# Macaron block: two spiking feed-forward halves around causal ALiBi attention

A Trainium2 kernel in raw Bass, and a series of changes to it. Each change is traced through the code, then its result is given.

The kernel processes 16 sequences of 512 by 128, each through a layer-normalised spiking feed-forward half, a 16-head causal attention with ALiBi biases, and a second feed-forward half. Every engine but SyncE runs a `head` that prepares weights and starts the first sequence, then `slot` calls of six beats for each pair of heads, then a `tail`. TensorE writes scores, transposes, value products and side work (projections, normalisation transposes and feed-forward tiles) into eight PSUM banks. ScalarE and VectorE copy results out, many of them as a float32r high half and a low remainder, while GpSimd normalises and squares and SyncE issues the loads, stores and placement copies. Order between and within engines comes from explicit counting semaphores such as `s_wlo`, `s_wtwice` and `s_xhi`, and from each engine's program order.

## The inputs

The reference program's inputs, by name, type and shape:

~~~text
L0_attn_x: float32 [16, 512, 128]
L0_attn_w_qkv: float32 [128, 3072]
L0_attn_w_out: float32 [1024, 128]
L0_attn_b_out: float32 [128]
L0_ffn_W_fc: float32 [512, 128]
L0_ffn_W_proj: float32 [128, 512]
~~~

## The kernel

This version passes the check below. Parts that the changes do not touch are left out, as marked.

~~~python
from contextlib import ExitStack
import concourse.bass as bass
from concourse import mybir
ALU = mybir.AluOpType
ACT = mybir.ActivationFunctionType
F32 = mybir.dt.float32
F32R = mybir.dt.float32r
P = 128
B, N, C = 16, 512, 128
HEADS, DH = 16, 64
F = 4 * C
NT = N // P
FC = F // P
PAIRS = HEADS // 2
INNER = HEADS * DH
SCALE = DH ** -0.5
EPS = 1e-5
BETA, THRESHOLD, STEPS = 0.9, 1.0, 5
SLOPES = [2.0 ** (-0.5 * (h + 1)) for h in range(HEADS)]
MASKED = 3.0e38
TILES = [[(1, 3)], [(1, 2)], [(0, 3)], [(0, 2)], [(1, 1), (0, 1)], [(1, 0), (0, 0)]]
BEATS = len(TILES)
SEG = {hi: n for n, hi in enumerate(x for t in TILES for x in t)}
SEG_TILE = {hi: k for k, t in enumerate(TILES) for hi in t}
WIDTH = [(i + 1) * P for i in range(NT)]
PCOL = [sum(WIDTH[i + 1:]) for i in range(NT)]
PHEAD = sum(WIDTH)
TRUNS = [[(1, 2), (0, 2)], [(1, 1), (1, 3)], [(0, 1), (0, 3)], [(1, 0)], [(0, 0)]]
TNEEDS = [max(SEG_TILE[h, i] for h, j in runs for i in range(j, NT)) for runs in TRUNS]
TRING = 8
TBEAT = [[1, 2, 4, 5, 5]] * PAIRS
ATTBEAT = [4] * PAIRS
PVBEAT = [4] * PAIRS
PEORDER = [["DPT", "TPD", "TDP", "PTD", "TPD", "PTD"]] * PAIRS
ACTORDER = [["STAE"] * BEATS] * PAIRS
PVORDER = [0, 1, 2, 3]
PVLAST = [max(PVORDER.index(j) for _, j in runs) for runs in TRUNS]
def place_of(h, j):
    for t, runs in enumerate(TRUNS):
        col = 0
        for hh, jj in runs:
            if (hh, jj) == (h, j):
                return t, col
            col += (NT - jj) * P
SIDE = [
# ... lines 46 to 58 left out
FIRST = [(1, "q"), (1, "k"), (0, "q"), (0, "k")]
# ... lines 60 to 64 left out
def macaron_kernel(nc: bass.Bass, x, w_qkv, w_out, b_out, w_fc, w_proj, out):
    ctx = ExitStack()
    with ctx:
        def sb(name, shape, dt=F32):
            return ctx.enter_context(nc.sbuf_tensor(name, shape, dt))
        def sem(name):
            return ctx.enter_context(nc.semaphore(name))
        banks = [ctx.enter_context(nc.psum_tensor(f"bank{i}", [P, 512], F32)) for i in range(8)]
        score_bank, turn_bank, pv_bank, side_bank = banks[0:3], banks[3:5], banks[5], banks[6:8]
        last_out_bank = side_bank + score_bank[0:2]
        ident = sb("ident", [P, P])
        minus_half = sb("minus_half", [P, NT])
        eps = sb("eps", [P, NT])
        alibi = sb("alibi", [P, HEADS, N])
        wq_hi = sb("wq_hi", [P, INNER], F32R)
        wq_lo = sb("wq_lo", [P, INNER], F32R)
        wk_hi = sb("wk_hi", [P, INNER], F32R)
        wk_lo = sb("wk_lo", [P, INNER], F32R)
        wv_hi = sb("wv_hi", [P, INNER], F32R)
        wv_lo = sb("wv_lo", [P, INNER], F32R)
        wo = sb("wo", [P, PAIRS, C])
        wfc_hi = sb("wfc_hi", [P, F], F32R)
# ... lines 87 to 120 left out
        twice_view = queries[:, 1, :, :, :].rearrange("p h l n -> p (h l n)")
        def weights_twice(kind, low, h):
            return (("qk".index(kind) * 2 + low) * 2 + h) * P
        w_raw = prob[:, :, :, :].rearrange("p a h n -> p (a h n)")[:, 0:3 * INNER]
# ... lines 125 to 130 left out
        s_const, s_const0, s_dist0, s_wT = (sem(n) for n in ("s_const", "s_const0", "s_dist0", "s_wT"))
        s_wfc_hi, s_wfc_lo, s_wproj_out, s_whi, s_wlo, s_alibi = (
            sem(n) for n in ("s_wfc_hi", "s_wfc_lo", "s_wproj_out", "s_whi", "s_wlo", "s_alibi"))
        s_scores, s_biased, s_exp, s_rsum, s_norm = (sem(n) for n in ("s_scores", "s_biased", "s_exp", "s_rsum", "s_norm"))
        s_turned, s_turned_out, s_pv, s_att = (sem(n) for n in ("s_turned", "s_turned_out", "s_pv", "s_att"))
        s_q, s_qhi, s_qlo, s_k, s_khi, s_klo, s_v, s_vals = (
            sem(n) for n in ("s_q", "s_qhi", "s_qlo", "s_k", "s_khi", "s_klo", "s_v", "s_vals"))
        s_fc, s_relu, s_hid, s_y, s_ysb, s_spk = (
            {w: sem(f"{n}{w}") for w in (1, 3)} for n in ("s_fc", "s_relu", "s_hid", "s_y", "s_ysb", "s_spk"))
        s_stats, s_mv, s_ve, s_rstd, s_xn, s_xT, s_xhi, s_xlo = (
            {w: sem(f"{n}{w}") for w in (1, 2, 3)}
            for n in ("s_stats", "s_mv", "s_ve", "s_rstd", "s_xn", "s_xT", "s_xhi", "s_xlo"))
        s_spk_half = [sem("s_spk_first"), sem("s_spk_second")]
        s_block_half = sem("s_block_half")
        s_wvlo, s_wtwice, s_dup, s_dup_hi, s_first = sem("s_wvlo"), sem("s_wtwice"), sem("s_dup"), sem("s_dup_hi"), [sem("s_first0"), sem("s_first1")]
        s_out, s_x1, s_x1b, s_x2, s_x3 = (sem(n) for n in ("s_out", "s_x1", "s_x1b", "s_x2", "s_x3"))
        def wait(eng, semaphore, value):
            if not isinstance(value, int) or value > 0:
                eng.wait_ge(semaphore, value)
        def tile_no(b, p, k):
            return b * (PAIRS * BEATS) + (p * BEATS + k + 1)
        def turn_no(b, p, t):
            return b * (PAIRS * len(TRUNS)) + (p * len(TRUNS) + t + 1)
        def pair_no(b, p):
            return b * PAIRS + (p + 1)
        def qk_no(b, p):
            return b * PAIRS + p
        def twice_no(b, p, h):
            return (b * (PAIRS // 2) + (p + 1) // 2) * (16, 32)[h]
        def keys_no(b, p, h):
            return (b * (PAIRS // 2) + (p + 1) // 2) * (16, 32)[h]
        def pv_no(b, p, n):
            return b * (PAIRS * NT) + (p * NT + n + 1)
        def turn_slot(p, t):
            return (len(TRUNS) * p + t) % TRING
        def score_col(k, n):
            return n * 2 * P
        def v_no(b, q, i):
            return b * PAIRS + (2 * q + i + 1)
        def before(b, p, back):
            return (b, p - back) if p >= back else (b - 1, p - back + PAIRS)
        def exists(b, p):
            return not isinstance(b, int) or (0 <= b < B)
        def freed(kind, i, b, s):
            if kind in "qk":
                p = (s + 1) % PAIRS
                return ((s_qlo if kind == "q" else s_klo), qk_no(b, p)) if qk_no(b, p) > 0 else (s_first[0], 2)
            if kind == "v":
                return s_vals, v_no(b, s // 2, i)
            if kind in ("t1", "t2", "t3"):
                return s_xlo[int(kind[1])], b + 1
            if kind in ("fc1", "fc3"):
                return s_relu[int(kind[2])], b * FC + (i + 1)
            if kind in ("y1", "y3"):
                return s_ysb[int(kind[1])], b * 2 + (i + 1)
            return s_x2, b * NT + (i + 1)
# ... lines 187 to 195 left out
        def att_at(p, par):
            return PAIRS + p if p < 2 and par else p
# ... lines 198 to 208 left out
        def q_first(p):
            return [kind for s, _, kind, _, _ in SIDE if s == (p - 1) % PAIRS and kind in "qk"] == ["q", "k"]
        def side_at(s, k, offsets):
            s, k = (s, k) if k >= 0 else (s - 1, BEATS - 1)
            return [(n, kind, i, off, s) for n, (ss, kk, kind, i, off) in enumerate(SIDE)
                    if (ss, kk) == (s, k) and off in offsets]
        block = ctx.enter_context(nc.Block())
        @block.sync
        def _(sp):
            xt = x.rearrange("b (t p) c -> b p t c", p=P)
            ot = out.rearrange("b (t p) c -> b p t c", p=P)
            def load_x(b, par):
                wait(sp, s_x1, b - 1)
                sp.dma_start(x_in[:, par, :, :], xt[b] if isinstance(b, int) else
                             xt[bass.ds(b, 1)].rearrange("b p t c -> (b p) t c")).then_inc(s_xin[par], 16)
            def store_x(b):
                wait(sp, s_x3, b + 1)
                sp.dma_start(ot[b] if isinstance(b, int) else
                             ot[bass.ds(b, 1)].rearrange("b p t c -> (b p) t c"), x3[:, :, :]).then_inc(s_stored, 16)
            def place(b, p):
                top, low = slice(0, DH), slice(DH, P)
                par = p % 2
                def low_queries():
                    sp.wait_ge(s_qlo, qk_no(b, p))
                    for rows in (top, low):
                        sp.dma_start(queries[rows, par, 1, :, :].bitcast(F32),
                                     queries[low, par, 0, :, :].bitcast(F32)).then_inc(s_twice[par][1], 16)
                def low_keys():
                    sp.wait_ge(s_khi, qk_no(b, p))
                    sp.dma_start(keys[top, par, 1, :].bitcast(F32), keys[low, par, 0, :].bitcast(F32)).then_inc(s_keys[par][1], 16)
                    sp.wait_ge(s_klo, qk_no(b, p))
                    sp.dma_start(keys[low, par, 1, :].bitcast(F32), k_lo[low, :].bitcast(F32)).then_inc(s_keys[par][1], 16)
                def top_queries():
                    sp.wait_ge(s_twice[par][1], twice_no(b, p, 1))
                    sp.dma_start(queries[low, par, 0, :, :].bitcast(F32),
                                 queries[top, par, 0, :, :].bitcast(F32)).then_inc(s_twice[par][0], 16)
                def top_keys():
                    sp.wait_ge(s_keys[par][1], keys_no(b, p, 1))
                    sp.dma_start(keys[low, par, 0, :].bitcast(F32), k_lo[top, :].bitcast(F32)).then_inc(s_keys[par][0], 16)
                if q_first(p):
                    low_queries()
# ... lines 250 to 252 left out
                else:
# ... lines 254 to 256 left out
                    top_queries()
            def slots(b, par, last):
                if last >= 2:
                    load_x(b + 2, par)
# ... lines 261 to 267 left out
            sp.dma_start(proj_raw, w_proj).then_inc(s_wproj, 16)
            sp.dma_start(w_raw, w_qkv).then_inc(s_wqkv, 16)
            sp.dma_start(bias[:, :], b_out.rearrange("(a c) -> a c", a=1).to_broadcast([P, C])).then_inc(s_wo, 16)
            sp.dma_start(wo[:, :, :], w_out.rearrange("(m p) c -> p m c", p=P)).then_inc(s_wo, 16)
            load_x(1, 1)
            slots(0, 0, 2)
# ... lines 274 to 284 left out
        def _(pe):
            def product3(dst, w_hi, w_lo, m_hi, m_lo, low_made=None):
                pe.matmul(dst, w_hi, m_hi, start=True, stop=False)
                pe.matmul(dst, w_lo, m_hi, start=False, stop=False)
                if low_made:
                    pe.wait_ge(*low_made)
                return pe.matmul(dst, w_hi, m_lo, start=False, stop=True)
            def scores(b, p, k, par):
                first, i = TILES[k][0]
                if i == NT - 1 and (b, p) == (0, 0):
                    pe.wait_ge(s_first[first], 2)
                elif i == NT - 1:
                    pe.wait_ge(s_twice[p % 2][first], twice_no(b, p, first))
# ... lines 298 to 333 left out
            def qk_tile(dst, kind, b, p, par):
                if p == 0:
                    pe.wait_ge(s_xhi[2], b + 1)
                hi, lo, done = (wq_hi, wq_lo, s_q) if kind == "q" else (wk_hi, wk_lo, s_k)
                cols = slice(p * P, (p + 1) * P)
                product3(dst, hi[:, cols], lo[:, cols], xa_hi[:, par, :], xa_lo[:, par, :],
                         (s_xlo[2], b + 1) if p == 0 else None).then_inc(done, 1)
            def v_tile(dst, q, i, par):
                for n in range(2):
                    rows = slice((2 * i + n) * P, (2 * i + n + 1) * P)
                    cols = slice(q * 4 * DH, (q + 1) * 4 * DH)
                    mm = product3(dst[:, n * 4 * DH:(n + 1) * 4 * DH], xa_hi[:, par, rows], xa_lo[:, par, rows],
                                  wv_hi[:, cols], wv_lo[:, cols])
                mm.then_inc(s_v, 1)
            def norm_turn(dst, w, b):
                pe.wait_ge(s_xn[w], b + 1)
                for t in range(NT):
                    mm = pe.transpose(dst[:, t * P:(t + 1) * P], xn[:, t, :], ident[:, :])
                mm.then_inc(s_xT[w], 1)
            def fc_tile(dst, w, i, b):
                if i == 0:
                    pe.wait_ge(s_xhi[w], b + 1)
                rows = slice(i * P, (i + 1) * P)
                product3(dst, wfc_hi[:, rows], wfc_lo[:, rows], xf_hi[:, :], xf_lo[:, :],
                         (s_xlo[w], b + 1) if i == 0 else None).then_inc(s_fc[w], 1)
            def y_tile(dst, w, half, b):
                for i in range(FC):
# ... lines 361 to 366 left out
            def out_tile(dst, t, b, par):
                pe.wait_ge(s_att, pair_no(b, PAIRS - 1))
                for m in range(PAIRS):
                    mm = pe.matmul(dst[:, 0:C], attT[:, att_at(m, par), t * P:(t + 1) * P], wo[:, m, :],
                                   start=(m == 0), stop=(m == PAIRS - 1))
                mm.then_inc(s_out, 1)
            def last_out(t, pairs, par):
                for m in pairs:
                    mm = pe.matmul(last_out_bank[t][:, 0:C], attT[:, att_at(m, par), t * P:(t + 1) * P], wo[:, m, :],
                                   start=(m == 0), stop=(m == PAIRS - 1), skip_group_check=True)
                if pairs[-1] == PAIRS - 1:
                    mm.then_inc(s_out, 1)
            def side(n, kind, i, off, b, s, par, last):
                if last:
                    wait(pe, *last)
                dst = side_bank[n % 2][:, :]
                b, par = b + off, (par + off) % 2
                if kind in "qk":
                    qk_tile(dst, kind, b, (s + 1) % PAIRS, par)
                elif kind == "v":
                    v_tile(dst, s // 2, i, par)
                elif kind in ("t1", "t2", "t3"):
                    norm_turn(dst, int(kind[1]), b)
                elif kind in ("fc1", "fc3"):
                    fc_tile(dst, int(kind[2]), i, b)
                elif kind in ("y1", "y3"):
                    y_tile(dst, int(kind[1]), i, b)
                else:
                    out_tile(dst, i, b, par)
            first_bank = side_bank + turn_bank
            def keep_warm(count):
                for _ in range(count):
                    pe.matmul(pv_bank[:, 0:P], ident[:, :], ident[:, :], start=True, stop=True)
            def slot(b, s, par, offsets, between=None):
                t_of, pv_of = before(b, s, 1), before(b, s, 2)
                for k in range(BEATS):
                    if exists(b, s):
                        scores(b, s, k, par)
                    for part in PEORDER[s][k]:
                        if part == "P" and k == PVBEAT[s] and exists(*pv_of):
                            for j in PVORDER:
                                pv(*pv_of, j)
                        elif part == "T":
                            for t in range(len(TRUNS)):
                                if TBEAT[s][t] == k and exists(*t_of):
                                    turn(*t_of, t)
                        elif part == "D":
                            for n, kind, i, off, _ in side_at(s, k, offsets):
                                side(n, kind, i, off, b, s, par, last_user(n, b, offsets))
                    if between:
                        between(k)
            def chain(b, names, users=None):
                tiles = [(n, s, kind, i) for n, (s, _, kind, i, off) in enumerate(SIDE) if kind in names]
                users = dict(users or {})
                for n, s, kind, i in tiles:
                    side(n, kind, i, 0, b, s, b % 2, users.get(n % 2))
                    users[n % 2] = freed(kind, i, b, s)
                return users
            def head():
                pe.wait_ge(s_const, 2)
                for ready, raw, bank in ((s_wfc, fc_raw, score_bank[0]), (s_wproj, proj_raw, score_bank[1])):
                    pe.wait_ge(ready, 16)
                    for m in range(FC):
                        mm = pe.transpose(bank[:, m * P:(m + 1) * P], raw[:, m * P:(m + 1) * P], ident[:, :])
                    mm.then_inc(s_wT, 1)
                    if bank is score_bank[0]:
                        keep_warm(6)
                chain(0, ("t1",))
                keep_warm(5)
                pe.wait_ge(s_wfc_lo, 1)
                users = chain(0, ("fc1",), {n % 2: freed("t1", 0, 0, 0) for n, x in enumerate(SIDE) if x[2] == "t1"})
                pe.wait_ge(s_wproj_out, 1)
                users = chain(0, ("y1",), users)
                pe.wait_ge(s_x1, 1)
                keep_warm(9)
                users = chain(0, ("t2",), users)
                pe.wait_ge(s_xhi[2], 1)
                for m, (h, kind) in enumerate(FIRST):
                    if m < 2:
                        pe.wait_ge(s_wtwice, m + 3)
                        pe.wait_ge(*users[m])
                    product3(first_bank[m][:, :], *[twice_view[:, c:c + P] for c in (weights_twice(kind, low, h) for low in range(2))], xa_hi[:, 0, :], xa_lo[:, 0, :],
                             (s_xlo[2], 1) if m == 0 else None).then_inc(s_dup, 1)
                pe.wait_ge(s_wvlo, 1)
                pe.wait_ge(s_wo, 32)
                keep_warm(5)
            def tail():
                b, par = B - 1, (B - 1) % 2
                def early(k):
                    if k == 0:
                        pe.wait_ge(s_att, pair_no(b, PAIRS - 3))
                        wait(pe, s_biased, tile_no(b, PAIRS - 1, BEATS - 1))
                        for n in range(2):
                            wait(pe, *last_user(len(SIDE) - (len(SIDE) - n) % 2, b, (-1, 0)))
                    if k < NT:
                        last_out(k, range(PAIRS - 2), par)
                slot(B, 0, B % 2, (), early)
                slot(B, 1, B % 2, ())
                pe.wait_ge(s_att, pair_no(b, PAIRS - 1))
                for t in range(NT):
                    last_out(t, range(PAIRS - 2, PAIRS), par)
                keep_warm(16)
                users = chain(b, ("t3",), {n: (s_x2, b * NT + NT) for n in range(2)})
                keep_warm(5)
                chain(b, ("fc3", "y3"), users)
            run(pe, slot, head, tail)
        @block.vector
        def _(dve):
            def bias_wait(b, p, k):
                dve.wait_ge(s_scores, tile_no(b, p, k))
# ... lines 477 to 485 left out
            def recip(b, p, k):
                dve.wait_ge(s_exp, tile_no(b, p, k))
                cols = slice(SEG[TILES[k][0]], SEG[TILES[k][-1]] + 1)
                dve.reciprocal(rsum[:, p % 2, cols], sums[:, p % 2, cols]).then_inc(s_rsum, 1)
            def stats_of(w, src, b):
                for t in range(NT):
                    ins = dve.bn_stats(stats[:, w - 1, t, :], src[:, t, :])
                ins.then_inc(s_stats[w], 1)
            def aggregate(w, b):
                for t in range(NT):
                    ins = dve.bn_aggr(meanvar[:, w - 1, t, :], stats[:, w - 1, t, :])
                ins.then_inc(s_mv[w], 1)
            def normalise(w, src, b):
                dve.wait_ge(s_rstd[w], b + 1)
                if w == 1:
                    wait(dve, s_xT[2], b)
                elif w == 2:
                    dve.wait_ge(s_xT[1], b + 1)
                    wait(dve, s_xT[3], b - 1)
                else:
                    wait(dve, s_xT[1], min(b + 3, B) if isinstance(b, int) else b + 3)
                    wait(dve, s_xT[2], min(b + 2, B) if isinstance(b, int) else b + 2)
                for t in range(NT):
                    ins = dve.tensor_scalar(xn[:, t, :], src[:, t, :], meanvar[:, w - 1, t, 0:1],
                                            rstd[:, w - 1, t:t + 1], ALU.subtract, ALU.mult)
                ins.then_inc(s_xn[w], 1)
            spike_ops = 3 * (STEPS - 1) + 1
            def spike_step(w, b, n, half=None):
                cols, made, base = slice(0, N), s_spk[w], (b - 1 if w == 1 else b) * spike_ops
                if half is not None:
# ... lines 516 to 533 left out
                ins.then_inc(made, 1)
            def add_spikes(dst, src, w, b, done):
                dve.wait_ge(s_spk[w], (b if w == 1 else b + 1) * spike_ops)
                dve.scalar_tensor_tensor(out=dst, in0=spikes[:, :].rearrange("p (t c) -> p t c", c=C), scalar=0.5 / STEPS,
                                         in1=src, op0=ALU.mult, op1=ALU.add).then_inc(done, 1)
            def block_by_halves(dst, src, w, b, done):
                lead = 5
                for n in range(spike_ops + lead):
                    if n < spike_ops:
                        spike_step(w, b, n, 0)
                    if n >= lead:
                        spike_step(w, b, n - lead, 1)
                for half in range(2):
                    tiles = slice(half * NT // 2, (half + 1) * NT // 2)
                    dve.wait_ge(s_spk_half[half], spike_ops * (1 if w == 1 else 2))
                    dve.scalar_tensor_tensor(
                        out=dst[:, tiles, :], in0=spikes[:, half * N // 2:(half + 1) * N // 2].rearrange("p (t c) -> p t c", c=C),
                        scalar=0.5 / STEPS, in1=src[:, tiles, :], op0=ALU.mult,
                        op1=ALU.add).then_inc(s_block_half if half == 0 else done, 1)
            def finish1(b, par):
                add_spikes(x1[:, :, :], x_in[:, par, :, :], 1, b, s_x1)
            def stats2(b, par):
                dve.wait_ge(s_x1, b + 1)
                stats_of(2, x1, b)
                dve.tensor_tensor(x1b[:, par, :, :], x1[:, :, :],
                                  bias[:, :].rearrange("p (t c) -> p t c", t=1).to_broadcast([P, NT, C]), ALU.add).then_inc(s_x1b, 1)
            def residual2(src, t, b, par):
                dve.wait_ge(s_out, b * NT + (t + 1))
                if t == 0:
                    dve.wait_ge(s_x1b, b + 1)
                dve.tensor_tensor(x2[:, t, :], src[:, 0:C], x1b[:, par, t, :], ALU.add).then_inc(s_x2, 1)
            def stats3(b):
                dve.wait_ge(s_x2, b * NT + NT)
                stats_of(3, x2, b)
            def finish3(b):
                wait(dve, s_stored, b * 16)
                add_spikes(x3[:, :, :], x2[:, :, :], 3, b, s_x3)
            def low_half(n, kind, i, b, s, par):
                src = side_bank[n % 2][:, :]
                if kind == "q":
                    p = (s + 1) % PAIRS
                    dve.wait_ge(s_qhi, qk_no(b, p))
                    dve.tensor_tensor(q_lo[:, p % 2, 0, :], src, q_hi[:, p % 2, 0, :].bitcast(F32), ALU.subtract).then_inc(s_qlo, 1)
                elif kind == "k":
                    p = (s + 1) % PAIRS
                    dve.wait_ge(s_khi, qk_no(b, p))
                    bb, pp = before(b, p, 1)
                    for h in range(2):
                        wait(dve, s_keys[pp % 2][h], keys_no(bb, pp, h))
                    dve.tensor_tensor(k_lo[:, :], src, keys[:, p % 2, 0, :].bitcast(F32), ALU.subtract).then_inc(s_klo, 1)
                elif kind in ("t1", "t2", "t3"):
                    w = int(kind[1])
                    dve.wait_ge(s_xhi[w], b + 1)
                    hi, lo = (xa_hi[:, par, :], xa_lo[:, par, :]) if w == 2 else (xf_hi[:, :], xf_lo[:, :])
                    dve.tensor_tensor(lo, src, hi.bitcast(F32), ALU.subtract).then_inc(s_xlo[w], 1)
                elif kind == "out":
                    residual2(src, i, b, par)
# ... lines 591 to 617 left out
            AGGREGATE = [(LN1["aggregate"], 1, 1), (LN3["aggregate"], 3, -1), (LN2["aggregate"], 2, 1)]
            def slot(b, s, par, offsets):
                for k in range(BEATS):
                    for at, w, off in AGGREGATE:
                        if at == (s, k) and off in offsets:
                            dve.wait_ge(s_stats[w], b + off + 1)
                    if exists(b, s):
                        bias_wait(b, s, k)
                    last = (b, s, k - 2) if k >= 2 else (*before(b, s, 1), BEATS + k - 2)
                    if exists(*last[:2]):
                        recip(*last)
                    if exists(b, s):
                        bias_max(b, s, k)
                    for at, w, off in AGGREGATE:
                        if at == (s, k) and off in offsets:
                            aggregate(w, b + off)
                    for n, kind, i, off, ss in side_at(s, k - 1, offsets):
                        low_half(n, kind, i, b + off, ss, (par + off) % 2)
                    steps(b, s, k, par, offsets)
            def number(kind, i=0):
                return [n for n, x in enumerate(SIDE) if x[2:4] == (kind, i)][0]
            def head():
                dve.wait_ge(s_xin[0], 16)
                stats_of(1, x_in[:, 0, :, :], 0)
                dve.wait_ge(s_stats[1], 1)
                aggregate(1, 0)
                dve.wait_ge(s_wfc_hi, 1)
                dve.tensor_tensor(wfc_lo[:, :], score_bank[0][:, :], wfc_hi[:, :].bitcast(F32), ALU.subtract).then_inc(s_wfc_lo, 1)
                normalise(1, x_in[:, 0, :, :], 0)
                low_half(number("t1"), "t1", 0, 0, 0, 0)
                for i in range(FC):
                    dve.wait_ge(s_relu[1], i + 1)
                    dve.tensor_tensor(hid[:, i, :], hid[:, i, :], hid[:, i, :], ALU.mult).then_inc(s_hid[1], 1)
                def weights_low(m, hi, lo):
                    dve.wait_ge(s_whi, m + 1)
                    dve.scalar_tensor_tensor(out=lo[:, :], in0=w_raw[:, m * INNER:(m + 1) * INNER], scalar=-SCALE if m == 0 else 1.0,
                                             in1=hi[:, :].bitcast(F32), op0=ALU.mult, op1=ALU.subtract).then_inc(s_wlo, 1)
                block_by_halves(x1[:, :, :], x_in[:, 0, :, :], 1, 0, s_x1)
                dve.wait_ge(s_block_half, 1)
                for t in range(NT):
                    if t == NT // 2:
                        dve.wait_ge(s_x1, 1)
                    ins = dve.bn_stats(stats[:, 1, t, :], x1[:, t, :])
                ins.then_inc(s_stats[2], 1)
                dve.wait_ge(s_stats[2], 1)
                aggregate(2, 0)
                weights_low(0, wq_hi, wq_lo)
                normalise(2, x1, 0)
                weights_low(1, wk_hi, wk_lo)
                low_half(number("t2"), "t2", 0, 0, 0, 0)
                for m, (h, kind) in enumerate(FIRST):
                    dve.wait_ge(s_dup_hi, m + 1)
                    bank = (side_bank + turn_bank)[m]
                    if kind == "q":
                        ins = dve.tensor_tensor(q_lo[:, 0, h, :], bank[:, :], q_hi[:, 0, h, :].bitcast(F32), ALU.subtract)
                    else:
                        ins = dve.tensor_tensor(keys[DH:P, 0, h, :], bank[DH:P, :], keys[DH:P, 0, h, :].bitcast(F32), ALU.subtract)
                    ins.then_inc(s_first[h], 1)
                dve.wait_ge(s_alibi, 1)
            def tail():
                for s in range(2):
                    slot(B, s, B % 2, ())
                b = B - 1
                for t in range(NT):
                    residual2(last_out_bank[t], t, b, b % 2)
                    if t > 0:
                        dve.wait_ge(s_x2, b * NT + t)
                        dve.bn_stats(stats[:, 2, t - 1, :], x2[:, t - 1, :])
                dve.wait_ge(s_x2, b * NT + NT)
                dve.bn_stats(stats[:, 2, NT - 1, :], x2[:, NT - 1, :]).then_inc(s_stats[3], 1)
                dve.wait_ge(s_stats[3], b + 1)
                aggregate(3, b)
                normalise(3, x2, b)
                low_half(number("t3"), "t3", 0, b, 0, b % 2)
                for i in range(FC):
                    dve.wait_ge(s_relu[3], b * FC + (i + 1))
                    dve.tensor_tensor(hid[:, i, :], hid[:, i, :], hid[:, i, :], ALU.mult).then_inc(s_hid[3], 1)
                wait(dve, s_stored, b * 16)
                block_by_halves(x3[:, :, :], x2[:, :, :], 3, b, s_x3)
            run(dve, slot, head, tail)
        @block.scalar
        def _(act):
# ... lines 700 to 712 left out
            def turned_out(b, p, t):
                act.wait_ge(s_turned, turn_no(b, p, t))
                bb, pp = before(b, p, 2 if t < 3 else 1)
                wait(act, s_pv, pv_no(bb, pp, PVLAST[t + 2 if t < 3 else t - 3]))
                act.copy(probT[:, turn_slot(p, t), :], turn_bank[(len(TRUNS) * p + t) % 2][:, :]).then_inc(s_turned_out, 1)
            def att_out(b, p, par):
                act.wait_ge(s_pv, pv_no(b, p, NT - 1))
                if p == 2:
                    wait(act, s_out, b * NT)
                act.copy(attT[:, att_at(p, par), :], pv_bank[:, :]).then_inc(s_att, 1)
            def high_half(n, kind, i, b, s, par):
                src = side_bank[n % 2][:, :]
                if kind in "qk":
                    p = (s + 1) % PAIRS
                    dst, made, done = (q_hi, s_q, s_qhi) if kind == "q" else (keys, s_k, s_khi)
                    act.wait_ge(made, qk_no(b, p))
                    act.copy(dst[:, p % 2, 0, :], src).then_inc(done, 1)
                elif kind == "v":
                    q = s // 2
                    act.wait_ge(s_v, v_no(b, q, i))
                    wait(act, s_pv, pv_no(b, 2 * q - 3, NT - 1))
                    act.copy(vals[:, q % 2, 2 * i:2 * i + 2, :], src.rearrange("p (t n) -> p t n", t=2)).then_inc(s_vals, 1)
                elif kind in ("t1", "t2", "t3"):
                    w = int(kind[1])
                    act.wait_ge(s_xT[w], b + 1)
                    hi = xa_hi[:, par, :] if w == 2 else xf_hi[:, :]
                    if w == 1:
                        wait(act, s_fc[3], (b - 2) * FC)
                    if w == 3:
                        wait(act, s_fc[1], (b + 2) * FC + FC if not isinstance(b, int) else (min(b + 2, B - 1) + 1) * FC)
                    act.copy(hi, src).then_inc(s_xhi[w], 1)
                elif kind in ("fc1", "fc3"):
                    w = int(kind[2])
                    act.wait_ge(s_fc[w], b * FC + (i + 1))
                    if i == 0:
                        if w == 1:
                            wait(act, s_y[3], (b - 2) * 2)
                        else:
                            wait(act, s_y[1], (b + 3 if not isinstance(b, int) else min(b + 3, B)) * 2)
                    act.activation(hid[:, i, :], src, ACT.Relu).then_inc(s_relu[w], 1)
                elif kind in ("y1", "y3"):
                    w = int(kind[1])
                    act.wait_ge(s_y[w], b * 2 + (i + 1))
                    if w == 1:
                        wait(act, s_x3, b - 2)
                    else:
                        wait(act, s_x1, b + 3 if not isinstance(b, int) else min(b + 3, B))
                    act.copy(ysb[:, i * 2 * C:(i + 1) * 2 * C], src[:, 0:2 * C]).then_inc(s_ysb[w], 1)
            def slot(b, s, par, offsets):
                for k in range(BEATS):
                    for part in ACTORDER[s][k]:
                        if part == "S":
                            for n, kind, i, off, ss in side_at(s, k - 1, offsets):
                                high_half(n, kind, i, b + off, ss, (par + off) % 2)
                        elif part == "T":
                            for t in range(len(TRUNS)):
                                if TBEAT[s][t] == k and exists(*before(b, s, 1)):
                                    turned_out(*before(b, s, 1), t)
                        elif part == "A" and k == ATTBEAT[s] and exists(*before(b, s, 2)):
                            att_out(*before(b, s, 2), par if s >= 2 else 1 - par)
                        elif part == "E" and exists(b, s):
                            exps(b, s, k)
            def chain(b, names):
                for n, (s, _, kind, i, off) in enumerate(SIDE):
                    if kind in names:
                        high_half(n, kind, i, b, s, b % 2)
            def head():
                act.wait_ge(s_wT, 1)
                act.copy(wfc_hi[:, :], score_bank[0][:, :]).then_inc(s_wfc_hi, 1)
                act.wait_ge(s_wT, 2)
                act.copy(wproj[:, :, :].rearrange("p t c -> p (t c)"), score_bank[1][:, :]).then_inc(s_wproj_out, 1)
                def copy_twice(kind, low, weights):
                    first = weights_twice(kind, low, 0)
                    act.copy(twice_view[:, first:first + 4 * DH].rearrange("p (h a n) -> p h a n", h=2, a=2),
                             weights[:, 0:2 * DH].bitcast(F32).rearrange("p (h a n) -> p h a n", h=2, a=1).to_broadcast([P, 2, 2, DH])
                             ).then_inc(s_wtwice, 1)
                chain(0, ("t1", "fc1", "y1"))
                act.wait_ge(s_wqkv, 16)
                act.mul(wq_hi[:, :], w_raw[:, 0:INNER], -SCALE).then_inc(s_whi, 1)
                act.copy(wk_hi[:, :], w_raw[:, INNER:2 * INNER]).then_inc(s_whi, 1)
                act.copy(wv_hi[:, :], w_raw[:, 2 * INNER:3 * INNER]).then_inc(s_whi, 1)
                act.wait_ge(s_const, 3)
                act.wait_ge(s_whi, 3)
                copy_twice("q", 0, wq_hi)
                copy_twice("k", 0, wk_hi)
                for h in range(HEADS):
                    ins = act.mul(alibi[:, h, :], dist, SLOPES[h])
                ins.then_inc(s_alibi, 1)
                act.wait_ge(s_wlo, 1)
                copy_twice("q", 1, wq_lo)
                chain(0, ("t2",))
                act.wait_ge(s_wlo, 2)
                copy_twice("k", 1, wk_lo)
                for m, (h, kind) in enumerate(FIRST):
                    act.wait_ge(s_dup, m + 1)
                    if kind == "q":
                        ins = act.copy(q_hi[:, 0, h, :], (side_bank + turn_bank)[m][:, :])
                    else:
                        ins = act.copy(keys[:, 0, h, :], (side_bank + turn_bank)[m][:, :])
                    ins.then_inc(s_dup_hi, 1)
                act.wait_ge(s_wlo, 2)
                act.wait_ge(s_wvlo, 1)
            def tail():
                for s in range(2):
                    slot(B, s, B % 2, ())
                chain(B - 1, ("t3", "fc3", "y3"))
            run(act, slot, head, tail)
        @block.gpsimd
        def _(pool):
            def norm(b, p, k):
                pool.wait_ge(s_rsum, tile_no(b, p, k))
                for h, i in TILES[k]:
                    seg = SEG[h, i]
# ... lines 826 to 828 left out
            def square(w, i, b):
                pool.wait_ge(s_relu[w], b * FC + (i + 1))
                pool.tensor_tensor(hid[:, i, :], hid[:, i, :], hid[:, i, :], ALU.mult).then_inc(s_hid[w], 1)
            def inverse_std(w, b):
                pool.wait_ge(s_mv[w], b + 1)
                pool.tensor_tensor(vareps[:, w - 1, :], meanvar[:, w - 1, :, 1], eps[:, :], ALU.add).then_inc(s_ve[w], 1)
                pool.wait_ge(s_ve[w], b + 1)
                pool.tensor_tensor(rstd[:, w - 1, :], vareps[:, w - 1, :], minus_half[:, :], ALU.pow).then_inc(s_rstd[w], 1)
            def slot(b, s, par, offsets):
                for k in range(BEATS):
                    for at, w, off in ((LN1["rstd"], 1, 1), (LN3["rstd"], 3, -1), (LN2["rstd"], 2, 1)):
                        if at == (s, k) and off in offsets:
                            inverse_std(w, b + off)
                    last = (b, s, k - 2) if k >= 2 else (*before(b, s, 1), BEATS + k - 2)
                    if exists(*last[:2]):
                        norm(*last)
                    for n, kind, i, off, _ in side_at(s, k - 1, offsets):
                        if kind in ("fc1", "fc3"):
                            square(int(kind[2]), i, b + off)
            def head():
                pool.memset(ident[:, :], 0.0).then_inc(s_const0, 1)
                pool.iota(dist, pattern=[[-1, N]], base=N - P, channel_multiplier=1,
                          allow_small_or_imprecise_dtypes=True).then_inc(s_dist0, 1)
                pool.memset(eps[:, :], EPS)
                pool.memset(minus_half[:, :], -0.5).then_inc(s_const, 1)
                pool.wait_ge(s_const0, 1)
                pool.affine_select(out=ident[:, :], in_=ident[:, :], compare_op=ALU.not_equal, fill=1.0, base=0,
                                   pattern=[[-1, P]], channel_multiplier=1).then_inc(s_const, 1)
                pool.wait_ge(s_dist0, 1)
                pool.affine_select(out=dist, in_=dist, compare_op=ALU.is_ge, fill=MASKED, base=N - P,
                                   pattern=[[-1, N]], channel_multiplier=1).then_inc(s_const, 1)
                pool.wait_ge(s_const, 1)
                inverse_std(1, 0)
                inverse_std(2, 0)
                pool.wait_ge(s_xn[2], 1)
                pool.wait_ge(s_whi, 3)
                pool.tensor_tensor(wv_lo[:, :], w_raw[:, 2 * INNER:3 * INNER], wv_hi[:, :].bitcast(F32), ALU.subtract).then_inc(s_wvlo, 1)
                pool.wait_ge(s_wo, 32)
                pool.wait_ge(s_x1, 1)
                pool.tensor_tensor(x1b[:, 0, :, :], x1[:, :, :],
                                   bias[:, :].rearrange("p (t c) -> p t c", t=1).to_broadcast([P, NT, C]), ALU.add).then_inc(s_x1b, 1)
            def tail():
                for s in range(2):
                    slot(B, s, B % 2, ())
                inverse_std(3, B - 1)
            run(pool, slot, head, tail)
_INS = ['L0_attn_x', 'L0_attn_w_qkv', 'L0_attn_w_out', 'L0_attn_b_out', 'L0_ffn_W_fc', 'L0_ffn_W_proj']
_OUTS = [((16, 512, 128), 'float32')]
def kernel(**inputs):
    import numpy as _np
# ... lines 879 to 883 left out
    for name in _INS:
        a = _np.ascontiguousarray(inputs[name])
        arrays[f"in_{name}_dram"] = a
        args.append(nc.dram_tensor(f"in_{name}_dram", a.shape, _mybir.dt.from_np(a.dtype), kind="ExternalInput").ap())
    for i, (shape, dtype) in enumerate(_OUTS):
        dt = _mybir.dt.from_np(_np.dtype(dtype))
        args.append(nc.dram_tensor(f"out_{i}_dram", shape, dt, kind="ExternalOutput").ap())
# ... lines 891 to 895 left out
~~~

## The check

Each version is built for the chip and then run in the instruction-level simulator with its race detector on. The run must end, and the outputs must be finite and agree with the reference within bounds. A version can fail by a data race (a PSUM bank conflict among them), a semaphore race, a deadlock, NaN or inf, wrong values, a read of memory that it has not written, or a refusal by the build. The simulator fills memory that was never written with NaN and refuses most reads of bytes that still belong to an earlier tile.

## Change 1, to the kernel above

This one passes the check and is taken as given; a later change starts from it.

~~~diff
--- before.py
+++ after.py
@@ -447,9 +447,7 @@
                         pe.wait_ge(*users[m])
                     product3(first_bank[m][:, :], *[twice_view[:, c:c + P] for c in (weights_twice(kind, low, h) for low in range(2))], xa_hi[:, 0, :], xa_lo[:, 0, :],
                              (s_xlo[2], 1) if m == 0 else None).then_inc(s_dup, 1)
-                pe.wait_ge(s_wvlo, 1)
-                pe.wait_ge(s_wo, 32)
-                keep_warm(5)
+                keep_warm(6)
             def tail():
                 b, par = B - 1, (B - 1) % 2
                 def early(k):
~~~

## Change 2, on top of change 1

This one passes the check and is taken as given; some later changes start from it.

~~~diff
--- before.py
+++ after.py
@@ -142,7 +142,7 @@
             for n in ("s_stats", "s_mv", "s_ve", "s_rstd", "s_xn", "s_xT", "s_xhi", "s_xlo"))
         s_spk_half = [sem("s_spk_first"), sem("s_spk_second")]
         s_block_half = sem("s_block_half")
-        s_wvlo, s_wtwice, s_dup, s_dup_hi, s_first = sem("s_wvlo"), sem("s_wtwice"), sem("s_dup"), sem("s_dup_hi"), [sem("s_first0"), sem("s_first1")]
+        s_wtwice, s_dup, s_dup_hi, s_first = sem("s_wtwice"), sem("s_dup"), sem("s_dup_hi"), [sem("s_first0"), sem("s_first1")]
         s_out, s_x1, s_x1b, s_x2, s_x3 = (sem(n) for n in ("s_out", "s_x1", "s_x1b", "s_x2", "s_x3"))
         def wait(eng, semaphore, value):
             if not isinstance(value, int) or value > 0:
@@ -443,7 +443,7 @@
                 pe.wait_ge(s_xhi[2], 1)
                 for m, (h, kind) in enumerate(FIRST):
                     if m < 2:
-                        pe.wait_ge(s_wtwice, m + 3)
+                        pe.wait_ge(s_wtwice, 2 * m + 2)
                         pe.wait_ge(*users[m])
                     product3(first_bank[m][:, :], *[twice_view[:, c:c + P] for c in (weights_twice(kind, low, h) for low in range(2))], xa_hi[:, 0, :], xa_lo[:, 0, :],
                              (s_xlo[2], 1) if m == 0 else None).then_inc(s_dup, 1)
@@ -650,6 +650,7 @@
                     dve.wait_ge(s_whi, m + 1)
                     dve.scalar_tensor_tensor(out=lo[:, :], in0=w_raw[:, m * INNER:(m + 1) * INNER], scalar=-SCALE if m == 0 else 1.0,
                                              in1=hi[:, :].bitcast(F32), op0=ALU.mult, op1=ALU.subtract).then_inc(s_wlo, 1)
+                weights_low(0, wq_hi, wq_lo)
                 block_by_halves(x1[:, :, :], x_in[:, 0, :, :], 1, 0, s_x1)
                 dve.wait_ge(s_block_half, 1)
                 for t in range(NT):
@@ -659,9 +660,8 @@
                 ins.then_inc(s_stats[2], 1)
                 dve.wait_ge(s_stats[2], 1)
                 aggregate(2, 0)
-                weights_low(0, wq_hi, wq_lo)
+                weights_low(1, wk_hi, wk_lo)
                 normalise(2, x1, 0)
-                weights_low(1, wk_hi, wk_lo)
                 low_half(number("t2"), "t2", 0, 0, 0, 0)
                 for m, (h, kind) in enumerate(FIRST):
                     dve.wait_ge(s_dup_hi, m + 1)
@@ -671,6 +671,10 @@
                     else:
                         ins = dve.tensor_tensor(keys[DH:P, 0, h, :], bank[DH:P, :], keys[DH:P, 0, h, :].bitcast(F32), ALU.subtract)
                     ins.then_inc(s_first[h], 1)
+                weights_low(2, wv_hi, wv_lo)
+                dve.wait_ge(s_wo, 32)
+                dve.tensor_tensor(x1b[:, 0, :, :], x1[:, :, :],
+                                  bias[:, :].rearrange("p (t c) -> p t c", t=1).to_broadcast([P, NT, C]), ALU.add).then_inc(s_x1b, 1)
                 dve.wait_ge(s_alibi, 1)
             def tail():
                 for s in range(2):
@@ -784,23 +788,25 @@
                     act.copy(twice_view[:, first:first + 4 * DH].rearrange("p (h a n) -> p h a n", h=2, a=2),
                              weights[:, 0:2 * DH].bitcast(F32).rearrange("p (h a n) -> p h a n", h=2, a=1).to_broadcast([P, 2, 2, DH])
                              ).then_inc(s_wtwice, 1)
-                chain(0, ("t1", "fc1", "y1"))
+                chain(0, ("t1", "fc1"))
                 act.wait_ge(s_wqkv, 16)
                 act.mul(wq_hi[:, :], w_raw[:, 0:INNER], -SCALE).then_inc(s_whi, 1)
+                chain(0, ("y1",))
                 act.copy(wk_hi[:, :], w_raw[:, INNER:2 * INNER]).then_inc(s_whi, 1)
                 act.copy(wv_hi[:, :], w_raw[:, 2 * INNER:3 * INNER]).then_inc(s_whi, 1)
                 act.wait_ge(s_const, 3)
                 act.wait_ge(s_whi, 3)
                 copy_twice("q", 0, wq_hi)
-                copy_twice("k", 0, wk_hi)
                 for h in range(HEADS):
+                    if h == 2:
+                        act.wait_ge(s_wlo, 1)
+                        copy_twice("q", 1, wq_lo)
+                        copy_twice("k", 0, wk_hi)
                     ins = act.mul(alibi[:, h, :], dist, SLOPES[h])
                 ins.then_inc(s_alibi, 1)
-                act.wait_ge(s_wlo, 1)
-                copy_twice("q", 1, wq_lo)
-                chain(0, ("t2",))
                 act.wait_ge(s_wlo, 2)
                 copy_twice("k", 1, wk_lo)
+                chain(0, ("t2",))
                 for m, (h, kind) in enumerate(FIRST):
                     act.wait_ge(s_dup, m + 1)
                     if kind == "q":
@@ -808,8 +814,7 @@
                     else:
                         ins = act.copy(keys[:, 0, h, :], (side_bank + turn_bank)[m][:, :])
                     ins.then_inc(s_dup_hi, 1)
-                act.wait_ge(s_wlo, 2)
-                act.wait_ge(s_wvlo, 1)
+                act.wait_ge(s_wlo, 3)
             def tail():
                 for s in range(2):
                     slot(B, s, B % 2, ())
@@ -858,13 +863,6 @@
                 pool.wait_ge(s_const, 1)
                 inverse_std(1, 0)
                 inverse_std(2, 0)
-                pool.wait_ge(s_xn[2], 1)
-                pool.wait_ge(s_whi, 3)
-                pool.tensor_tensor(wv_lo[:, :], w_raw[:, 2 * INNER:3 * INNER], wv_hi[:, :].bitcast(F32), ALU.subtract).then_inc(s_wvlo, 1)
-                pool.wait_ge(s_wo, 32)
-                pool.wait_ge(s_x1, 1)
-                pool.tensor_tensor(x1b[:, 0, :, :], x1[:, :, :],
-                                   bias[:, :].rearrange("p (t c) -> p t c", t=1).to_broadcast([P, NT, C]), ALU.add).then_inc(s_x1b, 1)
             def tail():
                 for s in range(2):
                     slot(B, s, B % 2, ())
~~~

## Change 3, on top of change 2

~~~diff
--- before.py
+++ after.py
@@ -650,7 +650,6 @@
                     dve.wait_ge(s_whi, m + 1)
                     dve.scalar_tensor_tensor(out=lo[:, :], in0=w_raw[:, m * INNER:(m + 1) * INNER], scalar=-SCALE if m == 0 else 1.0,
                                              in1=hi[:, :].bitcast(F32), op0=ALU.mult, op1=ALU.subtract).then_inc(s_wlo, 1)
-                weights_low(0, wq_hi, wq_lo)
                 block_by_halves(x1[:, :, :], x_in[:, 0, :, :], 1, 0, s_x1)
                 dve.wait_ge(s_block_half, 1)
                 for t in range(NT):
~~~

The change removes the `weights_low(0, wq_hi, wq_lo)` call that precedes `block_by_halves` in VectorE's `head`. Two things are to be checked: whether `wq_lo` is written before `copy_twice("q", 1, wq_lo)` and `qk_tile` read it, and whether `s_wlo` can reach each value that ScalarE's `head` waits for, given what VectorE itself waits for.

In the version it starts from, one call passes `wq_lo` to `weights_low` as `lo`, and the diff removes it. VectorE's `head` keeps `weights_low(1, wk_hi, wk_lo)` after `aggregate(2, 0)` and `weights_low(2, wv_hi, wv_lo)` after the `FIRST` loop, each adding 1 to `s_wlo`. At `h == 2` ScalarE executes `act.wait_ge(s_wlo, 1)`. The `wk_lo` call satisfies it, since the `s_whi` count of 2 which that call needs was supplied by ScalarE earlier. The next instruction, `copy_twice("q", 1, wq_lo)`, reads `weights[:, 0:2 * DH]`, 128 columns of a buffer that nothing has written.

The counts hold a second fault. `act.wait_ge(s_wlo, 2)` stands before `chain(0, ("t2",))`, while the second increment stands behind VectorE's `low_half` for `t2`, which waits for `s_xhi[2]` from that chain. The two engines would block each other, and the final `act.wait_ge(s_wlo, 3)` has only two increments. In ScalarE's queue the `wq_lo` copy precedes both waits, so the unwritten read is met first.

Verdict: it reads memory that it has not written, or goes out of bounds.

Result: the version read memory that it had not written, or went out of bounds.

~~~text
RuntimeError: Attempt to read data for sbuf tensor wq_lo (id: 11) accessed memory that's uninitialized
~~~

## Change 4, on top of change 2

~~~diff
--- before.py
+++ after.py
@@ -797,16 +797,15 @@
                 act.wait_ge(s_const, 3)
                 act.wait_ge(s_whi, 3)
                 copy_twice("q", 0, wq_hi)
+                copy_twice("k", 0, wk_hi)
                 for h in range(HEADS):
-                    if h == 2:
-                        act.wait_ge(s_wlo, 1)
-                        copy_twice("q", 1, wq_lo)
-                        copy_twice("k", 0, wk_hi)
                     ins = act.mul(alibi[:, h, :], dist, SLOPES[h])
                 ins.then_inc(s_alibi, 1)
+                act.wait_ge(s_wlo, 1)
+                copy_twice("q", 1, wq_lo)
+                chain(0, ("t2",))
                 act.wait_ge(s_wlo, 2)
                 copy_twice("k", 1, wk_lo)
-                chain(0, ("t2",))
                 for m, (h, kind) in enumerate(FIRST):
                     act.wait_ge(s_dup, m + 1)
                     if kind == "q":
~~~

The change reorders ScalarE's `head`: `copy_twice("k", 0, wk_hi)` precedes the `alibi` loop, `copy_twice("q", 1, wq_lo)` follows it, and `chain(0, ("t2",))` precedes `copy_twice("k", 1, wk_lo)`. Two things are to be checked: whether all waits on `s_wlo`, `s_xhi[2]` and `s_wtwice` can be met in this order, and whether TensorE's first `product3` reads the low query weights after their copy completes.

ScalarE now issues two high copies, sixteen `alibi` multiplications, the low query copy, `chain(0, ("t2",))` and the low key copy. `s_wlo` gets 1 from `weights_low(0, wq_hi, wq_lo)`, ahead of `block_by_halves`, and 2 from `weights_low(1, wk_hi, wk_lo)`, ahead of `normalise(2, x1, 0)`. These need `s_whi` at 1 and 2, which ScalarE has raised earlier. The `t2` copy waits for TensorE's transposes, which need `normalise(2, x1, 0)` and nothing from the low key copy. So `s_xhi[2]` reaches 1, the low key copy then brings `s_wtwice` to 4, and TensorE's thresholds of 2 and 4 are both met.

For `m == 0` the product reads low query columns 384 to 511 of `twice_view`. A count of 2 now covers the two high copies only. TensorE first passes `pe.wait_ge(s_xhi[2], 1)`, whose increment is on the `t2` copy, issued after `copy_twice("q", 1, wq_lo)`. The Trainium skill's PSUM page gives ScalarE a strict FIFO queue with increments that fire on completion, so the low half is in place.

Verdict: it passes the check.

Result: the version passed the check.

## Change 5, to the kernel above

~~~diff
--- before.py
+++ after.py
@@ -443,7 +443,7 @@
                 pe.wait_ge(s_xhi[2], 1)
                 for m, (h, kind) in enumerate(FIRST):
                     if m < 2:
-                        pe.wait_ge(s_wtwice, m + 3)
+                        pe.wait_ge(s_wtwice, 2 * m + 2)
                         pe.wait_ge(*users[m])
                     product3(first_bank[m][:, :], *[twice_view[:, c:c + P] for c in (weights_twice(kind, low, h) for low in range(2))], xa_hi[:, 0, :], xa_lo[:, 0, :],
                              (s_xlo[2], 1) if m == 0 else None).then_inc(s_dup, 1)
~~~

The change replaces the `s_wtwice` threshold before TensorE's first two `FIRST` products, `m + 3`, with `2 * m + 2`. Two things are to be checked: whether the product for `m == 0` reads the low query half of `twice_view` after `copy_twice("q", 1, wq_lo)` completes, and whether the threshold for `m == 1` covers `copy_twice("k", 1, wk_lo)` and is a count that `s_wtwice` reaches.

The product for `m == 0` takes `(1, "q")` and reads columns 128 to 255 and 384 to 511 of `twice_view`. The low half, columns 256 to 511, is written by `copy_twice("q", 1, wq_lo)`. ScalarE issues query high, key high, query low, key low, so a count of 2 covers the high copies only. Ahead of the loop stands `pe.wait_ge(s_xhi[2], 1)`. Its increment is on the copy in ScalarE's `chain(0, ("t2",))`, issued after the query-low copy. The Trainium skill's PSUM page gives ScalarE a strict FIFO queue with increments that fire on completion, so the low query half is in place.

For `m == 1` both expressions give 4. The four `copy_twice` calls add 1 each, and the fourth is `copy_twice("k", 1, wk_lo)`. It waits for `s_wlo` at 2, which `weights_low(1, wk_hi, wk_lo)` supplies without needing any `FIRST` product. The count is reached, and the products for `m` of 2 and 3 follow in TensorE's program order.

Verdict: it passes the check.

Result: the version passed the check.
